# A change to a kernel

A Trainium2 kernel in raw Bass. Each change is traced through the code before it is run; then its result is given, and at the end why.

## The inputs

From the reference program:

~~~python
kernel_name = 'mk_xattn_ffn_d1_seqx_r2_a7a5c8'
~~~

The reference program's inputs, by name, type and shape:

~~~text
x: float32 [2, 2048, 512]
ctx_1024: float32 [2, 154, 512]
L0_xattn_Wq: float32 [512, 512]
L0_xattn_bq: float32 [512]
L0_xattn_Wk: float32 [512, 512]
L0_xattn_bk: float32 [512]
L0_xattn_Wv: float32 [512, 512]
L0_xattn_bv: float32 [512]
L0_xattn_Wo: float32 [512, 512]
L0_xattn_bo: float32 [512]
L0_ffn_wqkv: float32 [2, 512, 1536]
L0_ffn_q_scale: float32 [2, 64]
L0_ffn_k_scale: float32 [2, 64]
L0_ffn_wo: float32 [2, 512, 512]
L0_ffn_ln_g: float32 [2, 512]
L0_ffn_ln_b: float32 [2, 512]
L0_ffn_w1: float32 [2, 512, 2730]
L0_ffn_b1: float32 [2, 2730]
L0_ffn_w2: float32 [2, 1365, 512]
L0_ffn_b2: float32 [2, 512]
~~~

## The kernel

This version passes the check below. Parts that the changes do not touch are left out, as marked.

~~~python
from contextlib import ExitStack
import numpy as np
import concourse.bass as bass
from concourse import mybir
F32 = mybir.dt.float32
F32R = mybir.dt.float32r
ACT = mybir.ActivationFunctionType
ALU = mybir.AluOpType
AX = mybir.AxisListType
P = 128
B, N, D = 2, 2048, 512
T = B * N
DC = D // P
# ... lines 14 to 18 left out
QW = QUAD * SC
QK = -(-QW // P)
DEPTH, HEADS, DH, WIN = 2, 8, 64, 256
HID = int(D * 4 * 2 / 3)
MC = -(-HID // P)
TAIL = HID - (MC - 1) * P
GT = 4
G = GT * P
NT = T // P
NG = T // G
NI = NT // 4
KEYS = 3 * P
# ... lines 31 to 42 left out
        self.before = l * self.count
# ... lines 44 to 60 left out
def build(nc, io):
# ... lines 62 to 73 left out
    ps = ctx.enter_context(nc.psum_tensor("banks", [P, 8, 512], F32))
# ... lines 75 to 78 left out
    with ExitStack() as shared:
        def sb(name, shape):
            return [shared.enter_context(nc.sbuf_tensor(f"{name}_{x}", shape, F32R)) for x in "hl"]
        keep = dict(wq=sb("wq", [P, DC, D]), wo=sb("xwo", [P, DC, D]),
                    k_bd=sb("k_bd", [P, DC, 2, SC]),
                    v_bd=sb("v_bd", [P, DC, QK, P]),
                    x_in=shared.enter_context(nc.sbuf_tensor("x_in", [P, XSLOTS, GT, D], F32)),
                    ld_x=[sem(f"x_ld{s}") for s in range(XSLOTS)])
        context_phase(nc, io, ps, ident, sem, dict(ctx_k=ctx_k, ctx_v=ctx_v),
                      neg_half, zero_row, consts_done, (y_late, z_late), keep)
# ... lines 89 to 98 left out
def context_phase(nc, io, ps, ident, sem, dram, neg_half, zero_row, consts_done,
# ... lines 100 to 102 left out
    pe_t, ac_t, dv_t = sem("c_pe_t"), sem("c_ac_t"), sem("c_dv_t")
# ... lines 104 to 107 left out
    with ExitStack() as st:
# ... lines 109 to 126 left out
        with nc.Block() as block:
# ... lines 128 to 169 left out
            def _(e):
# ... lines 171 to 176 left out
                e.wait_ge(dv_t, DC)
# ... lines 178 to 187 left out
                                            [x[:, k, :] for x in wv], k == 0, k == DC - 1)
                    last.then_inc(pe_v, 1)
            @block.scalar
            def _(e):
                def round_weights(n0, n1):
                    for n in range(n0, n1):
                        e.wait_ge(w_ld[n % w.slots], w.landed(n))
                        e.activation(w.hi(n), w.staged(n), ACT.Copy).then_inc(w_hi, 1)
                for c in range(DC):
                    e.wait_ge(pe_t, c + 1)
                    e.activation(cT[0][:, c, :], ps[:, c, 0:BSC], ACT.Copy).then_inc(ac_t, 1)
                round_weights(0, VALUES_W)
                e.wait_ge(ld_small, 32)
                for c in range(DC):
                    e.wait_ge(pe_k, c + 1)
                    e.activation(k_full[:, c, :], ps[:, 4 + c, 0:BSC], ACT.Identity, bias=bk[:, c:c + 1]).then_inc(ac_k, 1)
                e.wait_ge(ac_k, DC)
                e.activation(kT[0][:], k_full[:], ACT.Copy).then_inc(ac_kh, 1)
                round_weights(VALUES_W, QUERIES_W)
                for t in range(TT):
                    e.wait_ge(dv_vf, t + 1)
                    e.activation(v[0][:, t, :], v_full[:, t, :], ACT.Copy).then_inc(ac_v, 1)
                round_weights(QUERIES_W, w.count)
            @block.vector
            def _(e):
                def rest_of_weights(n0, n1):
                    for n in range(n0, n1):
                        e.wait_ge(w_hi, w.done(n + 1))
                        e.tensor_tensor(w.lo(n), w.staged(n), w.hi(n).bitcast(F32), ALU.subtract).then_inc(w_lo, 1)
                for c in range(DC):
                    e.wait_ge(ac_t, c + 1)
                    e.tensor_tensor(cT[1][:, c, :], ps[:, c, 0:BSC], cT[0][:, c, :].bitcast(F32), ALU.subtract).then_inc(dv_t, 1)
                rest_of_weights(0, VALUES_W)
                e.wait_ge(ld_small, 32)
                e.wait_ge(ac_kh, 1)
                e.tensor_tensor(kT[1][:], k_full[:], kT[0][:].bitcast(F32), ALU.subtract).then_inc(dv_k, 1)
                rest_of_weights(VALUES_W, QUERIES_W)
                for t in range(TT):
                    e.wait_ge(pe_v, t + 1)
                    e.tensor_tensor(v_full[:, t, :], ps[0:SCH, t, :], bv[:], ALU.add).then_inc(dv_vf, 1)
                    e.wait_ge(ac_v, t + 1)
                    e.tensor_tensor(v[1][:, t, :], v_full[:, t, :], v[0][:, t, :].bitcast(F32), ALU.subtract).then_inc(dv_v, 1)
                rest_of_weights(QUERIES_W, w.count)
def cross_phase(nc, io, ps, ident, sem, neg_half, dram, zero_row, keep):
    ld_small = sem("x_small")
    ld_k, ld_v = ([sem(f"x_ld_{x}{half}") for half in range(2)] for x in "kv")
    st_x1, st_y = sem("x_st_x1"), sem("x_st_y")
    dv_own, dv_ve, pl_rs, dv_xn, pl_xb = sem("x_dv_own"), sem("x_dv_ve"), sem("x_pl_rs"), sem("x_dv_xn"), sem("x_pl_xb")
    pe_x, ac_x, dv_x = sem("x_pe_x"), sem("x_ac_x"), sem("x_dv_x")
    pe_q, ac_q, dv_q = sem("x_pe_q"), sem("x_ac_q"), sem("x_dv_q")
    pe_s, dv_max, ac_exp, dv_rc, pl_p = sem("x_pe_s"), sem("x_dv_max"), sem("x_ac_exp"), sem("x_dv_rc"), sem("x_pl_p")
    pe_t, ac_t, dv_t = sem("x_pe_t"), sem("x_ac_t"), sem("x_dv_t")
    pe_o, ac_o, dv_o = sem("x_pe_o"), sem("x_ac_o"), sem("x_dv_o")
    pe_w, dv_x1, dv_y = sem("x_pe_w"), sem("x_dv_x1"), sem("x_dv_y")
    dv_vy, pl_ry = sem("x_dv_vy"), sem("x_pl_ry")
    NS = DC * GT
    NM = DC * QK
    SCALE = float(XD) ** -0.5
    V_BANK, TURNS = 6, 7
    rows_of = [min(P, QW - k * P) for k in range(QK)]
    segments = [(r, k, max(SC * r, P * k), min(SC * (r + 1), P * (k + 1)))
                for r in range(QUAD) for k in range(QK) if max(SC * r, P * k) < min(SC * (r + 1), P * (k + 1))]
    K_HALVES, V_HALVES = ((0, 2), (2, DC)), ((0, DC - 1), (DC - 1, DC))
# ... lines 251 to 256 stand in the diff
            return st.enter_context(nc.sbuf_tensor(name, shape, dt))
        bq = sb("bq_cols", [P, DC])
        bo = sb("bo_rows", [P, D])
        xn = sb("xn", [P, GT, D])
        stats, stats_y = sb("x_stats", [P, GT, 6]), sb("y_stats", [P, GT, 6])
        mv, mv_y = sb("x_mv", [P, GT, 2]), sb("y_mv", [P, GT, 2])
        ve, ve_y = sb("x_ve", [P, GT]), sb("y_ve", [P, GT])
        rs, rs_y = sb("x_rs", [P, GT]), sb("y_rs", [P, GT])
        xT = [sb(f"xT_{x}", [P, DC, G], F32R) for x in "hl"]
        qT = [sb(f"xqT_{x}", [P, DC, G], F32R) for x in "hl"]
        mx = sb("x_mx", [P, NS, QUAD])
        nmx = sb("x_nmx", [P, NS, QUAD])
        sm = sb("x_sm", [P, NS, QUAD])
        rc = sb("x_rc", [P, NS, QUAD])
        prob = sb("x_prob", [P, 2, GT, QW])
        pT = [sb(f"xpT_{x}", [P, QK, G], F32R) for x in "hl"]
        oT = [sb(f"xoT_{x}", [P, DC, G], F32R) for x in "hl"]
        y = sb("y0_t", [P, GT, D])
        k_dram = dram["ctx_k"].rearrange("r (c s) -> r c s", c=DC)
        class Group:
            def __init__(self, it, before, turn):
                self.it, self.before, self.turn = it, before, turn
                self.first, self.last = it == 0, it == NG - 1
            def slot(self, off):
                return (self.before + off) % XSLOTS
            def round(self, off):
                return self.turn + (self.before + off) // XSLOTS
            def row(self, e, off, late=0):
                return (self.it + off) * G + late
        def run(e, body):
            body(Group(0, 0, 0), None)
            for turn in range((NG - 2) // XSLOTS):
                for s in range(XSLOTS):
                    body(Group(turn * XSLOTS + (1 + s), 1 + s, turn), s)
            body(Group(NG - 1, NG - 1, 0), None)
        with nc.Block() as block:
            @block.sync
            def _(e):
                def rows(ap, r):
                    return ap[bass.ds(r, G), :].rearrange("(t p) d -> p t d", p=P)
                e.dma_start(bq[:], io["bq"]).then_inc(ld_small, 16)
                e.dma_start(bo[:], io["bo"].to_broadcast([P, D])).then_inc(ld_small, 16)
                def load_keys(b, half):
                    c = slice(*K_HALVES[half])
                    for part in range(2):
                        src = k_dram[(b * 2 + part) * P:(b * 2 + part + 1) * P]
                        for r in range(QUAD):
                            e.dma_start(k_bd[part][r * XD:(r + 1) * XD, c, r % 2, :].bitcast(F32),
                                        src[r * XD:(r + 1) * XD, c]).then_inc(ld_k[half], 16)
                def load_values(b, half):
                    c = slice(*V_HALVES[half])
                    for part in range(2):
                        src = dram["ctx_v"][(b * 2 + part) * SC:(b * 2 + part + 1) * SC, :].rearrange("s (c n) -> s c n", c=DC)
                        for r, k, f0, f1 in segments:
                            e.dma_start(v_bd[part][f0 - k * P:f1 - k * P, c, k, r * XD:(r + 1) * XD].bitcast(F32),
                                        src[f0 - r * SC:f1 - r * SC, c, r * XD:(r + 1) * XD]).then_inc(ld_v[half], 16)
                def store_before(g, it):
                    r, r_late = g.row(e, -1), g.row(e, -1, 1)
                    if it is g.it and not g.last:
                        src = rows(io["x"], (it + 2) % NG * G)
                    e.wait_ge(dv_x1, GT * it)
                    e.dma_start(rows(dram["x1"], r), x_in[:, g.slot(-1)]).then_inc(st_x1, 16)
                    e.wait_ge(dv_y, GT * it)
                    if it is g.it and not g.last:
                        e.wait_ge(st_x1, 16 * it)
                        e.dma_start(x_in[:, g.slot(2)], src).then_inc(ld_x[g.slot(2)], 16)
                    e.dma_start(rows(dram["y"], r), y[:]).then_inc(st_y, 16)
                    e.dma_start(rows(dram["late"], r_late), y[:, :, HALF:D]).then_inc(st_y, 16)
                def body(g, s):
                    if g.first:
                        return
                    if s == XSLOTS - 1:
                        e.wait_ge(pe_s, NS * g.it + GT * K_HALVES[0][1])
                        load_keys(1, 0)
                    store_before(g, g.it)
                    if s == XSLOTS - 1:
                        e.wait_ge(pe_s, NS * g.it + GT * K_HALVES[1][1])
                        load_keys(1, 1)
                        for half, (_, c1) in enumerate(V_HALVES):
                            e.wait_ge(pe_o, DC * g.it + c1)
                            load_values(1, half)
                for load in (load_keys, load_values):
                    for half in range(2):
                        load(0, half)
                run(e, body)
                store_before(Group(NG, NG, 0), NG)
                e.wait_ge(st_x1, 16 * NG)
                e.wait_ge(st_y, 32 * NG)
                for s in range(XSLOTS):
                    e.wait_ge(ld_x[s], 16 * len(range(s, NG + 1, XSLOTS)))
                e.dma_start(dram["late"][N:N + 1, :], zero_row[:]).then_inc(st_y, 16)
                e.wait_ge(st_y, 32 * NG + 16)
            @block.gpsimd
            def _(e):
                def root(it):
                    e.wait_ge(dv_ve, it + 1)
                    e.tensor_tensor(rs[:], ve[:], neg_half[:, 0:GT], ALU.pow).then_inc(pl_rs, 1)
                def root_y(it):
                    e.wait_ge(dv_vy, it + 1)
                    e.tensor_tensor(rs_y[:], ve_y[:], neg_half[:, 0:GT], ALU.pow).then_inc(pl_ry, 1)
                def divide(it, c, tt):
                    p4 = prob[:, c % 2, tt, :].rearrange("p (r s) -> p r s", r=QUAD)
                    e.wait_ge(dv_rc, NS * it + (GT * c + tt + 1))
                    e.tensor_tensor(p4, p4, rc[:, (GT * c + tt) % NS, :].rearrange("p (r o) -> p r o", o=1)
                                    .to_broadcast([P, QUAD, SC]), ALU.mult).then_inc(pl_p, 1)
                def add_bias(it, slot, tt):
                    e.wait_ge(dv_xn, GT * it + GT)
                    e.tensor_tensor(x_in[:, slot, tt, :], x_in[:, slot, tt, :], bo[:], ALU.add).then_inc(pl_xb, 1)
                def body(g, s):
                    for q in range(DC):
                        for k in range(GT):
                            if not (g.last and q == DC - 1):
                                divide(g.it, q + 1, k)
                            if q >= 2 and k < 2 and not g.last:
                                add_bias(g.it + 1, g.slot(1), 2 * (q - 2) + k)
                            if q == 0 and k == 0 and not (g.first or g.last):
                                root(g.it + 1)
                            if q == 1 and k == 1 and not g.first:
                                root_y(g.it - 1)
                root(0)
                root(1)
                e.wait_ge(ld_small, 32)
                for k in range(GT):
                    add_bias(0, 0, k)
                for k in range(GT):
                    divide(0, 0, k)
                run(e, body)
# ... lines 384 to 395 stand in the diff
                        last = split_matmul(e, ps[:, TURNS, :], [x[:, k, c * P:(c + 1) * P] for x in wq],
                                            [x[:, k, :] for x in xT], k == 0, k == DC - 1)
                    last.then_inc(pe_q, 1)
                def scores(it, c, tt):
                    n = GT * c + tt
                    if tt == 0:
                        e.wait_ge(dv_q, DC * it + (c + 1))
                    e.wait_ge(ac_exp, max(NS * it + (n - 1), 0))
                    for pair in range(2):
                        r = slice(64 * pair, 64 * pair + 64)
                        last = split_matmul(e, ps[:, 2 * (n % 2) + pair, 0:2 * SC],
# ... lines 407 to 419 stand in the diff
                    c, k = divmod(m, QK)
                    if k == 0:
                        e.wait_ge(dv_o, DC * it + c)
                    e.wait_ge(dv_t, NM * it + (m + 1))
                    last = split_matmul(e, ps[:, V_BANK, :], [x[0:rows_of[k], c % DC, k, :] for x in v_bd],
                                        [x[0:rows_of[k], k, :] for x in pT], k == 0, k == QK - 1)
                    if k == QK - 1:
                        last.then_inc(pe_o, 1)
                def project(tt, bank, free):
                    free()
                    for c in range(DC):
                        last = split_matmul(e, ps[:, bank, :], [x[:, c, tt * P:(tt + 1) * P] for x in oT],
                                            [x[:, c, :] for x in wo], c == 0, c == DC - 1)
                    last.then_inc(pe_w, 1)
                def body(g, s):
                    it = g.it
                    def q_out(n):
# ... lines 437 to 444 stand in the diff
                    for q in range(DC):
                        for k in range(QK):
# ... lines 447 to 467 stand in the diff
                                values(it, m - 2)
                                values(it, m - 1)
                            elif k >= 2:
                                if k == 2 and q in (0, DC - 1):
                                    reloaded(ld_v[q // (DC - 1)], V_LOADED)
                                values(it, m - 2)
                            if k == GT and not (g.last and q >= DC - 2):
                                if (q, s) == (DC - 2, XSLOTS - 1):
                                    e.wait_ge(ld_k[0], g.turn * K_LOADED + 2 * K_LOADED)
                                if q == 0:
                                    reloaded(ld_k[1], K_LOADED)
                                scores(it, q + 2, 0)
# ... lines 480 to 495 stand in the diff
                scores(0, 0, 0)
                scores(0, 0, 1)
                queries(1, nothing)
                scores(0, 0, 2)
                scores(0, 0, 3)
                scores(0, 1, 0)
                for half in ld_v:
                    e.wait_ge(half, V_LOADED)
                run(e, body)
                values(NG, -2)
                values(NG, -1)
                e.wait_ge(dv_o, DC * NG)
                for tt in range(GT):
                    project(tt, tt, nothing)
            @block.scalar
            def _(e):
                def hi_x(it, k, bank):
                    e.wait_ge(pe_x, DC * it + k + 1)
                    e.activation(xT[0][:, k, :], ps[:, bank, :], ACT.Copy).then_inc(ac_x, 1)
                def hi_q(it, c):
                    e.wait_ge(pe_q, DC * it + (c + 1))
                    e.activation(qT[0][:, c % DC, :], ps[:, TURNS, :], ACT.Identity, bias=bq[:, c % DC:c % DC + 1]).then_inc(ac_q, 1)
                def exps(it, c, tt):
                    n = (GT * c + tt) % NS
                    e.wait_ge(dv_max, NS * it + (GT * c + tt + 1))
                    for r in range(QUAD):
                        ins = e.activation(prob[:, c % 2, tt, r * SC:(r + 1) * SC],
# ... lines 523 to 532 stand in the diff
                def body(g, s):
                    it = g.it
                    for q in range(DC):
                        more = not (g.last and q == DC - 1)
                        for k in range(QK):
                            if k == 1 and not (g.first and q == 0):
# ... lines 539 to 548 stand in the diff
                                exps(it, q + 2, 0)
                for k in range(DC):
                    hi_x(0, k, k)
                e.wait_ge(ld_small, 32)
                hi_q(0, 0)
                exps(0, 0, 0)
                exps(0, 0, 1)
                hi_q(0, 1)
                exps(0, 0, 2)
                exps(0, 0, 3)
                exps(0, 1, 0)
                run(e, body)
                hi_o(NG, -1)
            @block.vector
            def _(e):
                own = [0, 0]
                def mark(ins):
                    ins.then_inc(dv_own, 1)
                    own[0] += 1
                def settle():
                    e.wait_ge(dv_own, own[1] + own[0])
                def moments(slot, times, tiles):
                    if 0 in tiles:
                        e.wait_ge(ld_x[slot], times * 16 + 16)
                    for tt in tiles:
                        ins = e.bn_stats(stats[:, tt, :], x_in[:, slot, tt, :])
                    if GT - 1 in tiles:
                        mark(ins)
                        settle()
                        for tt in range(GT):
                            mark(e.bn_aggr(mv[:, tt, :], stats[:, tt, :]))
                        settle()
                        e.tensor_scalar(ve[:].rearrange("p (t o) -> p t o", o=1), mv[:, :, 1:2], EPS, None, ALU.add).then_inc(dv_ve, 1)
                def normalise(it, slot, tiles):
                    e.wait_ge(pl_rs, it + 1)
                    for tt in tiles:
                        e.tensor_scalar(xn[:, tt, :], x_in[:, slot, tt, :], mv[:, tt, 0:1], rs[:, tt:tt + 1],
                                        ALU.subtract, ALU.mult).then_inc(dv_xn, 1)
                def lo_x(it, k, bank):
                    e.wait_ge(ac_x, DC * it + k + 1)
                    e.tensor_tensor(xT[1][:, k, :], ps[:, bank, :], xT[0][:, k, :].bitcast(F32), ALU.subtract).then_inc(dv_x, 1)
                def lo_q(it, c):
                    e.wait_ge(ac_q, DC * it + (c + 1))
                    e.scalar_tensor_tensor(out=qT[1][:, c % DC, :], in0=ps[:, TURNS, :], scalar=bq[:, c % DC:c % DC + 1],
                                           in1=qT[0][:, c % DC, :].bitcast(F32), op0=ALU.add, op1=ALU.subtract).then_inc(dv_q, 1)
                def maxima(it, c, tt):
                    n = (GT * c + tt) % NS
                    e.wait_ge(pe_s, NS * it + (GT * c + tt + 1))
                    b0 = 2 * (n % 2)
                    mark(e.tensor_reduce(mx[:, n, :].rearrange("p (a r) -> p a r", a=2),
                                         ps[:, b0:b0 + 2, 0:2 * SC].rearrange("p a (r s) -> p a r s", r=2), AX.X, ALU.max))
                    settle()
                    e.tensor_scalar(nmx[:, n, :], mx[:, n, :], -SCALE, None, ALU.mult).then_inc(dv_max, 1)
                def recip(it, c, tt):
# ... lines 603 to 612 stand in the diff
                    e.tensor_tensor(oT[1][:, c % DC, :], ps[:, V_BANK, :], oT[0][:, c % DC, :].bitcast(F32), ALU.subtract).then_inc(dv_o, 1)
                def add_x1(it, slot, tt, bank):
                    if tt == 0:
                        e.wait_ge(pl_xb, GT * it + GT)
                    e.wait_ge(pe_w, GT * it + (tt + 1))
                    e.tensor_tensor(x_in[:, slot, tt, :], ps[:, bank, :], x_in[:, slot, tt, :], ALU.add).then_inc(dv_x1, 1)
                def moments_y(it, slot, tt):
                    e.wait_ge(dv_x1, GT * it + (tt + 1))
                    mark(e.bn_stats(stats_y[:, tt, :], x_in[:, slot, tt, :]))
                    settle()
                    mark(e.bn_aggr(mv_y[:, tt, :], stats_y[:, tt, :]))
                    if tt == GT - 1:
                        settle()
                        e.tensor_scalar(ve_y[:].rearrange("p (t o) -> p t o", o=1), mv_y[:, :, 1:2], EPS, None, ALU.add).then_inc(dv_vy, 1)
                def finish(it, slot, tt):
                    if tt == 0:
                        e.wait_ge(pl_ry, it + 1)
                        e.wait_ge(st_y, 32 * it)
                    e.tensor_scalar(y[:, tt, :], x_in[:, slot, tt, :], mv_y[:, tt, 0:1], rs_y[:, tt:tt + 1],
                                    ALU.subtract, ALU.mult).then_inc(dv_y, 1)
                def body(g, s):
                    it, old = g.it, not g.first
                    own[0], own[1] = 0, OWN_BEFORE if g.first else OWN * it + (OWN_BEFORE + OWN_FIRST - OWN)
                    for q in range(DC):
# ... lines 637 to 643 stand in the diff
                                lo_q(it, q + 2)
                            if k < GT - 1 and more:
                                maxima(it, q + 1, k + 1)
                            if k == 1 and (q or old):
# ... lines 648 to 656 stand in the diff
                                normalise(it + 1, g.slot(1), (0, 1) if k == 1 else (2, 3))
                            if x1_of is not None and old:
                                moments_y(it - 1, g.slot(-1), x1_of)
                            if (q, k) == (1, 2) and old:
                                for tt in range(GT):
                                    finish(it - 1, g.slot(-1), tt)
                            if (q, k) in ((DC - 1, 2), (DC - 1, 4)) and not g.last:
                                moments(g.slot(2), g.round(2), (0, 1) if k == 2 else (2, 3))
                    assert g.last or own[0] == (OWN_FIRST if g.first else OWN), own[0]
                moments(0, 0, range(GT))
                normalise(0, 0, range(GT))
                for k in range(DC):
                    lo_x(0, k, k)
                moments(1, 0, range(GT))
                e.wait_ge(ld_small, 32)
                lo_q(0, 0)
                maxima(0, 0, 0)
                maxima(0, 0, 1)
                recip(0, 0, 0)
                lo_q(0, 1)
                maxima(0, 0, 2)
                recip(0, 0, 1)
                maxima(0, 0, 3)
                recip(0, 0, 2)
                recip(0, 0, 3)
                maxima(0, 1, 0)
                assert own[0] == OWN_BEFORE
                run(e, body)
                lo_o(NG, -1)
                slot = (NG - 1) % XSLOTS
                for tt in range(GT):
                    add_x1(NG - 1, slot, tt, tt)
                    moments_y(NG - 1, slot, tt)
                for tt in range(GT):
                    finish(NG - 1, slot, tt)
def attention_sems(sem):
    s = {n: [sem(f"a_{n}{u}") for u in range(4)] for n in ("ld_h", "ld_rot", "ld_y", "st")}
    for n in ("ld_small", "k_copy", "dv_own", "pe_h", "ac_h", "dv_h", "pe_qkv", "ac_sq", "dv_ssq", "pl_rn", "dv_norm",
              "pl_tab", "pl_m1", "pl_m2", "pl_rot", "ac_v", "dv_v", "pe_r", "ac_r", "dv_r", "pe_s", "dv_s", "ac_exp", "dv_rc", "dv_p",
              "pe_t", "ac_t", "dv_t", "pe_o", "ac_o", "dv_o", "pe_w", "dv_y"):
        s[n] = sem(f"a_{n}")
    s["w_ld"], s["w_hi"], s["w_lo"] = [sem(f"w_attn_ld{k}") for k in range(SLOTS["w_attn"])], sem("w_attn_hi"), sem("w_attn_lo")
    return s
def attention_phase(nc, io, ps, ident, s, neg_half, l, dram, zero_row):
    LH = NT * HEADS
    with ExitStack() as st:
        def sb(name, shape, dt=F32):
            return st.enter_context(nc.sbuf_tensor(f"{name}{l}", shape, dt))
        wqkv = [sb(f"wqkv_{x}", [P, DC, 3 * D], F32R) for x in "hl"]
        wo = [sb(f"wo_{x}", [P, DC, D], F32R) for x in "hl"]
        hT = [sb(f"hT_{x}", [P, DC, P], F32R) for x in "hl"]
        qT = [sb(f"qT_{x}", [P, 2, DC, P], F32R) for x in "hl"]
        kT = [sb(f"kT_{x}", [P, DC, 6, P], F32R) for x in "hl"]
        v = [sb(f"v_{x}", [P, 4, D], F32R) for x in "hl"]
        pT = [sb(f"pT_{x}", [P, 4, KEYS], F32R) for x in "hl"]
        oT = [sb(f"oT_{x}", [P, DC, P], F32R) for x in "hl"]
        h_in = sb("h_in", [P, 4, D])
        y_in = sb("y_in", [P, 4, D])
        rot = sb("rot", [P, 4, 4, DH])
        qk_scale = sb("qk_scale", [P, 4, DH])
        sq = sb("sq", [P, 2, D])
        ssq = sb("ssq", [P, 2, HEADS])
        rn = sb("rn", [P, 2, HEADS])
# ... lines 720 to 747 left out
        def turn(n):
            return (0, 1, 7)[n % 3]
        def bank_qkv(t, a):
            return turn(7 * t if a == 2 else 7 * t - 2 + a)
        def bank_h(t):
            return turn(7 * t - 6)
        def bank_y(t):
            return turn(7 * t + 16)
        def bank_r(t, a):
            return turn(7 * t + 3 + a)
        with nc.Block() as block:
# ... lines 759 to 862 left out
            def _(e):
# ... lines 864 to 871 left out
                def project(t, a):
                    if t >= NT:
                        return
                    e.wait_ge(s["dv_h"], nth(NT, t + 1))
                    if a == 0:
                        e.wait_ge(s["dv_y"], nth(NT, t - 2))
                    else:
                        e.wait_ge(s["dv_r"], nth(2 * NT, 2 * t - 1 if a == 1 else 2 * t))
                    for k in range(DC):
                        last = split_matmul(e, ps[:, bank_qkv(t, a), :], [x[:, k, :] for x in hT],
                                            [x[:, k, a * D:(a + 1) * D] for x in wqkv], k == 0, k == DC - 1)
                    last.then_inc(s["pe_qkv"], 1)
# ... lines 884 to 911 left out
                def transpose_p(t, h):
                    n = HEADS * t + h
                    e.wait_ge(s["dv_p"], nth(LH, n + 1))
                    e.wait_ge(s["dv_t"], nth(LH, n - 1))
                    for k in range(first_block(t), 3):
                        last = e.transpose(ps[:, 4 + h % 2, k * P:(k + 1) * P], prob[:, n % 4, k * P:(k + 1) * P], ident[:])
                    last.then_inc(s["pe_t"], 1)
                def values(t, h):
                    n = HEADS * t + h
                    e.wait_ge(s["dv_t"], nth(LH, n + 1))
# ... lines 922 to 925 left out
                    for k in range(first_block(t), 3):
                        slot = (t + 2 + k) % 4
                        last = split_matmul(e, ps[0:DH, O_BANK, (h % 4) * P:(h % 4 + 1) * P],
                                            [x[:, slot, h * DH:(h + 1) * DH] for x in v],
                                            [x[:, n % 4, k * P:(k + 1) * P] for x in pT], k == first_block(t), k == 2)
# ... lines 931 to 942 left out
                for a in range(3):
                    e.wait_ge(w_lo, w.done(DC * (a + 1)))
                    project(0, a)
                transpose_h(1)
                transpose_qk(0)
                project(1, 0)
                project(1, 1)
                scores(0, 0)
                for t in range(NT):
                    for p in range(4):
# ... lines 953 to 958 left out
                        if p == 0:
                            project(t + 1, 2)
                        elif p == 1:
                            transpose_h(t + 2)
                            output(t - 1)
                        elif p == 2:
                            transpose_qk(t + 1)
                            project(t + 2, 0)
                        else:
                            project(t + 2, 1)
# ... lines 969 to 972 left out
            def _(e):
                def round_weights(n0, n1):
                    for n in range(n0, n1):
                        e.wait_ge(w_ld[n % w.slots], w.landed(n))
                        e.activation(w.hi(n), w.staged(n), ACT.Copy).then_inc(w_hi, 1)
                def hi_h(t):
                    if t < NT:
                        e.wait_ge(s["pe_h"], nth(NT, t + 1))
                        e.activation(hT[0][:].rearrange("p c t -> p (c t)"), ps[:, bank_h(t), :], ACT.Copy).then_inc(s["ac_h"], 1)
# ... lines 982 to 985 left out
                def hi_v(t):
                    if t < NT:
                        e.wait_ge(s["pe_qkv"], nth(3 * NT, 3 * t + 3))
                        e.wait_ge(s["pe_o"], nth(LH, HEADS * (t - 1)))
                        e.activation(v[0][:, t % 4, :], ps[:, bank_qkv(t, 2), :], ACT.Copy).then_inc(s["ac_v"], 1)
                def hi_qk(t):
                    if t < NT:
                        for a in range(2):
# ... lines 994 to 1000 left out
                            e.activation(dst, ps[:, bank_r(t, a), :].rearrange("p (c t) -> p c t", c=DC), ACT.Copy).then_inc(s["ac_r"], 1)
# ... lines 1002 to 1010 left out
                def hi_p(t, h):
                    n = HEADS * t + h
                    e.wait_ge(s["pe_t"], nth(LH, n + 1))
                    e.wait_ge(s["pe_o"], nth(LH, n - 3))
                    e.activation(pT[0][:, n % 4, seen(t)], ps[:, 4 + h % 2, seen(t)], ACT.Copy).then_inc(s["ac_t"], 1)
                def hi_o(t, half):
# ... lines 1017 to 1021 left out
                    for odd in range(2):
                        src = ps[0:DH, O_BANK, :].rearrange("p (c o t) -> p c o t", c=2, o=2)[:, :, odd, :]
                        e.activation(oT[0][DH * odd:DH * odd + DH, 2 * half:2 * half + 2, :], src, ACT.Copy).then_inc(s["ac_o"], 1)
# ... lines 1025 to 1037 left out
                for t in range(NT):
                    for p in range(4):
                        if p == 0:
                            hi_o(t - 1, 1)
                        elif p == 2:
                            hi_o(t, 0)
                        hi_p(t, 2 * p)
                        hi_p(t, 2 * p + 1)
# ... lines 1046 to 1049 left out
                        elif p == 1:
                            hi_h(t + 2)
                        elif p == 2:
# ... lines 1053 to 1058 left out
            def _(e):
# ... lines 1060 to 1109 left out
                def lo_p(t, h):
                    n = HEADS * t + h
                    e.wait_ge(s["ac_t"], nth(LH, n + 1))
                    e.tensor_tensor(pT[1][:, n % 4, seen(t)], ps[:, 4 + h % 2, seen(t)], pT[0][:, n % 4, seen(t)].bitcast(F32),
                                    ALU.subtract).then_inc(s["dv_t"], 1)
# ... lines 1115 to 1147 left out
                for t in range(NT):
                    for p in range(4):
                        if p == 0:
                            norms(t + 1, 1)
                        elif p == 2:
                            residual(t - 1)
                        elif p == 3:
# ... lines 1155 to 1159 left out
                        elif p == 1:
                            lo_v(t + 1)
                        elif p == 2:
                            lo_o(t, 0)
                        lo_p(t, 2 * p)
                        lo_p(t, 2 * p + 1)
# ... lines 1166 to 1171 left out
                        elif p == 1:
                            lo_h(t + 2)
                        elif p == 2:
# ... lines 1175 to 1179 left out
def ffn_sems(sem):
    s = {n: sem(f"f_{n}") for n in (
        "ld_small", "ld_in", "ld_res", "st", "dv_own", "dv_ve", "pl_rs", "dv_z", "pe_x", "ac_x", "dv_xh", "dv_x",
# ... lines 1183 to 1185 left out
def ffn_phase(nc, io, ps, ident, s, neg_half, l, dram, zero_row):
    rows_of = [P] * (MC - 1) + [TAIL]
    cols = [[(x * HID + m * P, x * HID + m * P + rows_of[m]) for x in range(2)] for m in range(MC)]
    OWN = 1 + GT
    with ExitStack() as st:
# ... lines 1191 to 1230 left out
        with nc.Block() as block:
            @block.sync
            def _(e):
# ... lines 1234 to 1240 left out
                def load_in(g, behind):
                    a, b = rows(dram["src"], g)[:, :, 0:HALF], rows(dram["src_late"], g)
                    if behind is not None:
# ... lines 1244 to 1293 left out
            def _(e):
                def transpose_x(g, k, behind):
                    e.wait_ge(s["dv_z"], at(GT, g, GT))
                    if k >= 2:
                        e.wait_ge(s["ac_x"], at(DC, g, k - 1))
                    elif behind is not None:
                        e.wait_ge(s["dv_u"], at(MC, behind, MC - 1))
                    for tt in range(GT):
                        last = e.transpose(ps[:, 2 + k % 2, tt * P:(tt + 1) * P], h_in[:, tt, k * P:(k + 1) * P], ident[:])
                    last.then_inc(s["pe_x"], 1)
                def hidden(g, m):
                    if m == 0:
                        e.wait_ge(s["dv_x"], at(DC, g, DC))
# ... lines 1307 to 1309 left out
                    for x in range(2):
                        c = slice(*cols[m][x])
                        for k in range(DC):
                            last = split_matmul(e, ps[0:rows_of[m], 2 * (m % 2) + x, :], [y[:, k, c] for y in w1],
                                                [y[:, k, :] for y in xT], k == 0, k == DC - 1)
                        last.then_inc(s["pe_g" if x else "pe_a"], 1)
                def output(g, m):
# ... lines 1317 to 1321 left out
                    for tt in range(GT):
                        r = slice(0, rows_of[m])
# ... lines 1324 to 1344 left out
            def _(e):
                def round_weights(n0, n1):
                    for n in range(n0, n1):
                        e.wait_ge(w_ld[n % w.slots], w.landed(n))
                        e.activation(w.hi(n), w.staged(n), ACT.Copy).then_inc(w_hi, 1)
                e.wait_ge(s["ld_small"], 16 * SMALL * l + 16 * (SMALL - 1))
                def affine(g, k):
                    e.wait_ge(s["pe_x"], at(DC, g, k + 1))
                    e.wait_ge(s["dv_x"], at(DC, g, k - 1))
                    e.activation(x_full[:, k % 2, :], ps[:, 2 + k % 2, :], ACT.Identity, bias=lb[:, k:k + 1], scale=lg[:, k:k + 1]).then_inc(s["ac_x"], 1)
                def body(g):
                    for m in range(MC):
                        r = slice(0, rows_of[m])
# ... lines 1358 to 1364 left out
                        e.activation(u[0][r, m % 2, :], u_full[r, m % 2, :], ACT.Copy).then_inc(s["ac_u"], 1)
# ... lines 1366 to 1377 left out
            def _(e):
# ... lines 1379 to 1399 left out
                def split_x(g, k):
# ... lines 1401 to 1403 left out
                    e.tensor_tensor(xT[1][:, k, :], x_full[:, k % 2, :], xT[0][:, k, :].bitcast(F32), ALU.subtract).then_inc(s["dv_x"], 1)
                def body(g):
                    for m in range(MC):
                        r = slice(0, rows_of[m])
# ... lines 1408 to 1448 left out
def window_masks():
    q, k = np.arange(P)[:, None], np.arange(KEYS)[None, :] - 2 * P
    mask = np.where((k <= q) & (q <= k + WIN), np.float32(0), np.float32(MASKED)).astype(np.float32)
    first = np.repeat(mask[None, None, :, 0:2 * P], NI, 0).repeat(2, 1)
    for i in range(0, NI, NI // B):
        first[i, 0] = MASKED
        first[i, 1, :, 0:P] = MASKED
    return mask, np.ascontiguousarray(first.reshape(NI * 2 * P, 2 * P))
# ... lines 1457 to 1485 left out
~~~

## The check

Each version is built for the chip and then run in the instruction-level simulator with its race detector on. The run must end, and the outputs must be finite and agree with the reference within bounds. A version can fail by a data race, a semaphore race, a deadlock, NaN or inf, wrong values, a read of memory that it has not written, or a refusal by the build. The simulator fills memory that was never written with NaN and refuses most reads of bytes that still belong to an earlier tile. The race detector takes semaphore waits and drains, with what follows from them, as order. Queue order serves between TensorE's matmuls and transposes, except in the row-tile case below; on another engine it does not order a compute instruction's write after an earlier compute instruction's read, whatever the distance. It also counts as data races, when nothing orders them, two engines on one PSUM bank and 32-partition quadrant, reads included; two matmuls from different row tiles of one tiling mode into one bank and quadrant; and two Pool instructions in which different Q7 cores both read or both write the same 16 partitions, the cores being counted from each operand's start partition. A wait on an engine's compute instruction covers its earlier compute instructions. Most reads of SBUF or PSUM bytes last written under another tensor's name are refused, padding included.

## Change 1, to the kernel above

~~~diff
--- before.py
+++ after.py
@@ -251,6 +251,12 @@
     K_LOADED, V_LOADED = 16 * 2 * QUAD, 16 * 2 * len(segments)
     LEAD = 1 + GT
     OWN_BEFORE, OWN_FIRST, OWN = 2 * LEAD + GT + 1, LEAD + NS, LEAD + NS + 2 * GT
+    X_SLOT = {(1, 3): 0, (1, 4): 1, (2, 0): 2, (2, 1): 3}
+    def turn(q, k, x):
+        return QK * q + k + sum((a, b) < (q, k) for a, b in X_SLOT) + x
+    def in_turn(n):
+        return next((QK * q + k, X_SLOT[q, k] if x else None) for q in range(DC) for k in range(QK) for x in range(2)
+                    if (not x or (q, k) in X_SLOT) and turn(q, k, x) == n)
     wq, wo, k_bd, v_bd, x_in, ld_x = (keep[name] for name in ("wq", "wo", "k_bd", "v_bd", "x_in", "ld_x"))
     with ExitStack() as st:
         def sb(name, shape, dt=F32):
@@ -384,12 +390,23 @@
                 root_y(NG - 1)
             @block.tensor
             def _(e):
-                def transpose_x(it, k, bank, free):
+                def transpose_x(it, k, bank):
                     e.wait_ge(dv_xn, GT * it + GT)
-                    free()
                     for tt in range(GT):
                         last = e.transpose(ps[:, bank, tt * P:(tt + 1) * P], xn[:, tt, k * P:(k + 1) * P], ident[:])
                     last.then_inc(pe_x, 1)
+                def bank_of_turn(it, n, last_group):
+                    if last_group:
+                        e.wait_ge(dv_t, max(NM * it + n - 1, 0))
+                    elif n < 2:
+                        e.wait_ge(dv_t, max(NM * it + n - 1, 0))
+                    else:
+                        m, c = in_turn(n - 2)
+                        if c is None:
+                            e.wait_ge(dv_t, NM * it + m + 1)
+                        else:
+                            e.wait_ge(dv_x, DC * (it + 1) + c + 1)
+                    return 4 + n % 2
                 def queries(c, free):
                     free()
                     for k in range(DC):
@@ -407,13 +424,13 @@
                                             [x[r, c % DC, tt * P:(tt + 1) * P] for x in qT],
                                             [x[r, c % DC, :, :].rearrange("p a s -> p (a s)") for x in k_bd], True, True)
                     last.then_inc(pe_s, 1)
-                def transpose_p(it, m):
+                def transpose_p(it, m, last_group):
                     c, k = divmod(m, QK)
                     if k == 0:
                         e.wait_ge(pl_p, NS * it + GT * (c + 1))
-                    e.wait_ge(dv_t, max(NM * it + (m - 1), 0))
+                    bank = bank_of_turn(it, m if last_group else turn(c, k, 0), last_group)
                     for tt in range(GT):
-                        last = e.transpose(ps[0:rows_of[k], 4 + m % 2, tt * P:(tt + 1) * P],
+                        last = e.transpose(ps[0:rows_of[k], bank, tt * P:(tt + 1) * P],
                                            prob[:, c % 2, tt, k * P:k * P + rows_of[k]], ident[:])
                     last.then_inc(pe_t, 1)
                 def values(it, m):
@@ -437,8 +454,6 @@
                         return lambda: e.wait_ge(dv_q, DC * it + n)
                     def w_out(n):
                         return lambda: e.wait_ge(dv_x1, GT * it + (n - GT))
-                    def x_out(n):
-                        return lambda: e.wait_ge(dv_x, DC * it + (DC + n))
                     def reloaded(half, loaded):
                         if s == 0 or g.last:
                             e.wait_ge(half, 3 * loaded if g.last else g.turn * loaded + loaded)
@@ -447,21 +462,18 @@
                             m = QK * q + k
                             if k < GT - 1 and not (g.last and q == DC - 1):
                                 scores(it, q + 1, k + 1)
-                            transpose_p(it, m)
+                            transpose_p(it, m, g.last)
+                            if (q, k) in X_SLOT and not g.last:
+                                transpose_x(it + 1, X_SLOT[q, k], bank_of_turn(it, turn(q, k, 1), False))
                             if (q, k) == (0, 1):
                                 queries(2, q_out(2))
-                            elif (q, k) == (0, 3) and not g.first:
-                                project(1, TURNS, w_out(1))
-                            elif (q, k) == (0, 4) and not g.first:
-                                project(2, TURNS, w_out(2))
                             elif (q, k) == (1, 0) and not g.first:
                                 project(3, TURNS, w_out(3))
                             elif (q, k) == (1, 2):
                                 queries(3, q_out(3) if g.first else w_out(4))
-                            elif (q, k) == (2, 1) and not g.last:
-                                transpose_x(it + 1, 3, TURNS, x_out(3))
                             elif (q, k) == (2, 2) and not g.last:
-                                queries(0, x_out(4))
+                                e.wait_ge(dv_x, DC * it + 2 * DC)
+                                queries(0, q_out(4))
                             elif (q, k) == (3, 2) and not g.last:
                                 queries(1, q_out(5))
                             if k == 0 and not (g.first and q == 0):
@@ -480,16 +492,12 @@
                             if (q, k) == (0, 2) and not g.first:
                                 e.wait_ge(dv_o, DC * it)
                                 project(0, TURNS, q_out(3))
-                            elif (q, k) == (1, 3) and not g.last:
-                                transpose_x(it + 1, 0, TURNS, q_out(4))
-                            elif (q, k) == (1, 4) and not g.last:
-                                transpose_x(it + 1, 1, TURNS, x_out(1))
-                            elif (q, k) == (2, 0) and not g.last:
-                                transpose_x(it + 1, 2, TURNS, x_out(2))
+                            elif (q, k) in ((0, 3), (0, 4)) and not g.first:
+                                project(k - 2, TURNS, w_out(k - 2))
                 def nothing():
                     pass
                 for k in range(DC):
-                    transpose_x(0, k, k, nothing)
+                    transpose_x(0, k, k)
                 queries(0, lambda: e.wait_ge(dv_x, DC))
                 for half in ld_k:
                     e.wait_ge(half, K_LOADED)
@@ -523,10 +531,10 @@
                                            ps[:, 2 * (n % 2) + r // 2, (r % 2) * SC:(r % 2 + 1) * SC], ACT.Exp,
                                            bias=nmx[:, n, r:r + 1], scale=SCALE, accum_out=sm[:, n, r:r + 1])
                     ins.then_inc(ac_exp, 1)
-                def hi_p(it, m):
+                def hi_p(it, m, bank):
                     k = m % QK
                     e.wait_ge(pe_t, NM * it + m + 1)
-                    e.activation(pT[0][0:rows_of[k], k, :], ps[0:rows_of[k], 4 + m % 2, :], ACT.Copy).then_inc(ac_t, 1)
+                    e.activation(pT[0][0:rows_of[k], k, :], ps[0:rows_of[k], bank, :], ACT.Copy).then_inc(ac_t, 1)
                 def hi_o(it, c):
                     e.wait_ge(pe_o, DC * it + (c + 1))
                     e.activation(oT[0][:, c % DC, :], ps[:, V_BANK, :], ACT.Copy).then_inc(ac_o, 1)
@@ -539,10 +547,9 @@
                                 hi_o(it, q - 1)
                             if k == (2 if q == 0 else 3) and (q < 2 or not g.last):
                                 hi_q(it, q + 2)
-                            hi_p(it, QK * q + k)
-                            x_of = {(1, 3): 0, (1, 4): 1, (2, 0): 2, (2, 1): 3}.get((q, k))
-                            if x_of is not None and not g.last:
-                                hi_x(it + 1, x_of, TURNS)
+                            hi_p(it, QK * q + k, 4 + (QK * q + k if g.last else turn(q, k, 0)) % 2)
+                            if (q, k) in X_SLOT and not g.last:
+                                hi_x(it + 1, X_SLOT[q, k], 4 + turn(q, k, 1) % 2)
                             if k < GT - 1 and more:
                                 exps(it, q + 1, k + 1)
                             if k == GT and not (g.last and q >= DC - 2):
@@ -603,10 +610,10 @@
                     n = (GT * c + tt) % NS
                     e.wait_ge(ac_exp, NS * it + (GT * c + tt + 1))
                     e.reciprocal(rc[:, n, :], sm[:, n, :]).then_inc(dv_rc, 1)
-                def lo_p(it, m):
+                def lo_p(it, m, bank):
                     k = m % QK
                     e.wait_ge(ac_t, NM * it + m + 1)
-                    e.tensor_tensor(pT[1][0:rows_of[k], k, :], ps[0:rows_of[k], 4 + m % 2, :],
+                    e.tensor_tensor(pT[1][0:rows_of[k], k, :], ps[0:rows_of[k], bank, :],
                                     pT[0][0:rows_of[k], k, :].bitcast(F32), ALU.subtract).then_inc(dv_t, 1)
                 def lo_o(it, c):
                     e.wait_ge(ac_o, DC * it + (c + 1))
@@ -637,7 +644,6 @@
                         more = not (g.last and q == DC - 1)
                         for k in range(QK):
                             x1_of = {(0, 3): 0, (0, 4): 1, (1, 0): 2, (1, 1): 3}.get((q, k))
-                            x_of = {(1, 3): 0, (1, 4): 1, (2, 0): 2, (2, 1): 3}.get((q, k))
                             if x1_of is not None and old:
                                 add_x1(it - 1, g.slot(-1), x1_of, TURNS)
                             if k == (2 if q == 0 else 3) and (q < 2 or not g.last):
@@ -648,9 +654,9 @@
                                 lo_o(it, q - 1)
                             if k < GT and more:
                                 recip(it, q + 1, k)
-                            lo_p(it, QK * q + k)
-                            if x_of is not None and not g.last:
-                                lo_x(it + 1, x_of, TURNS)
+                            lo_p(it, QK * q + k, 4 + (QK * q + k if g.last else turn(q, k, 0)) % 2)
+                            if (q, k) in X_SLOT and not g.last:
+                                lo_x(it + 1, X_SLOT[q, k], 4 + turn(q, k, 1) % 2)
                             if k == GT and not (g.last and q >= DC - 2):
                                 maxima(it, q + 2, 0)
                             if (q, k) in ((0, 1), (0, 2)) and not g.last:
~~~

### Trace

1. The diff, hunk by hunk.
 - Constants: `X_SLOT`, `turn`, `in_turn` are added as Python helpers.
 - PE: `transpose_x` loses `free`. `bank_of_turn` chooses bank 4 or 5 and waits on `dv_t` or `dv_x`. `transpose_p` takes its bank from it.
 - PE body: `x_out` goes. The x transposes move from bank 7 (`TURNS`) to banks 4/5, right after `transpose_p`. `queries(0)` now waits on `dv_x` and `q_out(4)`. `project(1)` and `project(2)` move later within steps (0,3) and (0,4).
 - Prologue: `transpose_x(0, k, k)`.
 - ACT and DVE: `hi_p`, `lo_p`, `hi_x`, `lo_x` take computed banks. The old `x_of` tables go.

2. Sizes. `k == GT` occurs within `range(QK)`, and the pattern `values(it, m - 2)`, `values(it, m - 1)` with the tail `values(NG, -2)`, `values(NG, -1)` fits QK = 5, so NM = 20. DC = 4, NG = 8. The line giving SC is left out.
 Turn numbers by hand: (0,0)..(0,4) are 0..4. (1,0),(1,1),(1,2) are 5,6,7. (1,3) is 8 with x 9. (1,4) is 9+1 = 10 with x 11. (2,0) is 12 with x 13. (2,1) is 14 with x 15. (2,2),(2,3),(2,4) are 16,17,18. (3,0)..(3,4) are 19..23. Every number from 0 to 23 occurs once, so `next(...)` always finds exactly one entry.

3. Does some name shadow `turn`? `run` has a local loop variable `turn`, and `Group.__init__` has a parameter of that name. Both are local to their own functions and neither calls the helper. The bodies use `g.turn`, an attribute. No printed use of `x_of` or `x_out` remains. `q_out` is still defined above its uses.

4. Is each bank free before a PE write? Take a middle group, it = 3.
 - n=0: wait `dv_t` >= 59. Count 59 is m=18 of group 2, at (3,3), turn 22, bank 4. Turn 0 uses bank 4.
 - n=1: wait 60, m=19, turn 23, bank 5.
 - Turn 9 (x, c=0): `in_turn(7)` is m=7, wait 68.
 - Turn 10: `in_turn(8)` is m=8, wait 69.
 - Turn 11: `in_turn(9)` is c=0, wait `dv_x` >= 4*4+1 = 17. `lo_x(4, 0)` raises it to 17.
 - Turns 13, 15, 17: `dv_x` >= 18, 19, 20. Turn 17 is `transpose_p` (2,3), which takes bank 5 from x c=3.
 - Turns 12, 14, 16, 18: m=9,10,11,12, all bank 4. Turn 19: `in_turn(17)` is m=13, bank 5. Turn 23: `in_turn(21)` is m=17.
 Each wait names the DVE reader of the previous occupant. That reader waited on `ac_t` or `ac_x`, so the ACT read is covered too.

5. Group edges. Group 0, n=0: `max(-1, 0)` is 0, with no earlier use of banks 4/5 in this phase; the x prologue uses banks 0..3, and `queries(0, ...)` waits `dv_x` >= DC before any score writes there. Group 7 has no x, so the bank is 4 + m%2 and the wait 140+m-1. For m=0 that is 139, turn 22 of group 6, bank 4. The other engines compute `QK * q + k if g.last else turn(q, k, 0)`, the same parity. The parenthesis encloses the conditional before `% 2`, so 4 is added in both cases.

6. Can two engines be on one bank? ACT reads turn n only after `pe_t` or `pe_x` of turn n, which PE issued after DVE finished turn n-2. DVE reads turn n only after ACT. While bank 5 holds x, bank 4 holds p. No unordered pair shows.

7. The removed `q_out(4)` before x transpose 0 also held `hi_x` back from overwriting `xT` while `queries(3)` reads it. Is that lost? PE issues `queries(3)` at (1,2) and `transpose_x(it + 1, 0, ...)` at (1,3). `hi_x` waits `e.wait_ge(pe_x, DC * it + k + 1)`. The Trainium skill's TensorE page says matmuls complete in program order, and a wait on a compute instruction covers the engine's earlier compute instructions, so the `xT` reads are done. `lo_x` follows through `ac_x`. The earlier DVE read of `xT[0]` is covered since PE waited for all of that group's `dv_x` before its queries.

8. Bank 7. Sequence: `queries(2)`, projects 0..3, `queries(3)`, `queries(0)`, `queries(1)`. At (2,2) `q_out(4)` waits `dv_q` >= 4it+4, which is `lo_q(it, 3)`, the last reader. The separate `dv_x` >= 4it+8 covers all four `lo_x` of the next group, the data `queries(0)` reads. `queries(1)` waits for `lo_q(it, 4)`. This closes.

9. The moved projects. (0,3) gives `project(1, TURNS, w_out(1))`, wait `dv_x1` >= 4it-3, raised by `add_x1(…, 0)` at the head of DVE (0,3). (0,4) gives `project(2)` with 4it-2, `add_x1` 1 at the head of DVE (0,4), which needs only `project(1)`. (1,0) `project(3)` needs `add_x1` 2, which needs `project(2)`, already issued.
 Could `hi_o(it, 0)` overwrite `oT` first? It needs `pe_o` from `values(it, 4)`, m-1 of step (1,0), after `project(3)`. At (0,4) only `values(it, 2)` is issued. PE completion order then protects `oT`.

10. Deadlock, steps (1,3) to (2,2). PE (1,3): turn 8 needs m=6, x 9 needs m=7, from DVE (1,1) and (1,2). PE (1,4): m=8 and x c=0, from DVE (1,3), whose `lo_q(it, 3)` needs `queries(3)` from PE (1,2). PE (2,0): m=9 and c=1, DVE (1,4), both before `maxima(it, 3, 0)` there. PE (2,1): m=10 and c=2, DVE (2,0); `maxima(it, 3, 1)` ahead of them needs scores issued at PE (2,0) before the transposes. PE (2,2): m=11 and c=3, DVE (2,1); its `lo_o(it, 1)` needs `values(it, 9)`, issued in PE (2,0).
 At (0,4) `scores(it, 2, 0)` now precedes `project(2)`, and needs `lo_q(it, 2)` from DVE (0,2). No wait points forward.

11. Other buffers. `xn`: `normalise(it + 1)` at (0,1) overwrites it after `lo_x(it, 3)` on the same DVE, which followed `pe_x` for the last reader. `dv_xn` >= 4(it+1)+4 is met at (0,2). `pT` slot k: `values(m-5)` is issued before `transpose_p(m)`, and `hi_p` waits `pe_t`. `scores(it, 3, 0)` waits on its own `dv_q` count, so it did not rely on the removed wait. The `dv_own` marks are unchanged, so the `own[0]` assertion still counts the same.

12. Legality: transposes still write fp32 from SBUF to one PSUM bank of 512 columns. A 128-row x transpose in a bank that held fewer rows is read only after being fully written, and a later p turn reads only `rows_of[k]` rows. Nothing accumulates in banks 4/5.

13. Weighing: no fault was found. The riskiest new access is the x transpose sharing bank 5 with the probability transposes, above all turn 17 over x c=3, closed by `e.wait_ge(dv_x, DC * (it + 1) + c + 1)`. Next is the `xT` overwrite after the dropped wait, closed by `hi_x` waiting on `pe_x`. The forecast is a pass.

Verdict before the run: it passes the check (chance of passing: 93 in 100).

### Result

The version passed the check.

## Why change 1 passed

A near version failed with a data race:

~~~text
RaceCondition: Single-core race (core 0)
WRITE(xoT_h) without proper synchronization with prior op READ(xoT_h) which is PE instruction #601, but this WRITE is only synchronized with PE instructions through #599.
Prior Instruction I-1565 :  PE Matmult out=[dt.float32@banks_set+3584:[[4096, 128], [1, 512]]] in=[dt.float32r@xwo_l_set:[[2048, 128], [1, 512]], dt.float32r@xoT_h_set+384:[[2048, 128], [1, 128]]] start_tensor_calc=False stop_tensor_calc=False tile_size=(128, 128) tile_position=(0, 0) 
[cut]
~~~

From that version to this one:

~~~diff
--- before.py
+++ after.py
@@ -468,4 +468,6 @@
                             if (q, k) == (0, 1):
                                 queries(2, q_out(2))
+                            elif (q, k) == (1, 0) and not g.first:
+                                project(3, TURNS, w_out(3))
                             elif (q, k) == (1, 2):
                                 queries(3, q_out(3) if g.first else w_out(4))
@@ -491,7 +493,6 @@
                                 e.wait_ge(dv_o, DC * it)
                                 project(0, TURNS, q_out(3))
-                            elif (q, k) in ((0, 3), (0, 4), (1, 0)) and not g.first:
-                                tt = {(0, 3): 1, (0, 4): 2, (1, 0): 3}[q, k]
-                                project(tt, TURNS, w_out(tt))
+                            elif (q, k) in ((0, 3), (0, 4)) and not g.first:
+                                project(k - 2, TURNS, w_out(k - 2))
                 def nothing():
                     pass
~~~

The easiest break is moving the projections after the `values` calls. The changed code moves only `project(1, ...)` and `project(2, ...)`, at (0,3) and (0,4). There the latest values call is `values(it, 2)`, which does not raise `pe_o`. At (1,0) the queue issues `values(it, 3)` and `values(it, 4)`, and the second has k == QK - 1, so it runs `last.then_inc(pe_o, 1)`. `hi_o(it, 0)` waits for that count and then overwrites `oT[0]`. The line `project(3, TURNS, w_out(3))` stands ahead of those calls, so the `pe_o` wait also covers its reads.

The near version issued `project(3, ...)` after them. The message fits: the prior read is a PE Matmult on `xoT_h_set+384`, which is tt = 3, into `banks_set+3584`, which is bank 7. The write is synchronized only through PE #599, while the read is #601. The writer is not named; it is likely `hi_o`. The deciding rule is the check's: a wait on an engine's compute instruction covers its earlier compute instructions, not later ones.

The shared banks 4 and 5 hold because `bank_of_turn` waits for the DVE reader two turns back, through `dv_t` or `dv_x`.

On a chip. No chip run of this version is shown, and a pass in the simulator leaves that open.

The trace in hindsight. Step 9 decided it: it put `values(it, 4)` after `project(3)` and only `values(it, 2)` at (0,4), exactly the order that the near version broke. Step 13 ranks the bank 5 sharing and the `xT` overwrite as riskiest and leaves out `oT`, where the near run failed, though step 9 had closed it. Recounting group 3 gives 59, 60, 68, 69 and `dv_x` 17 to 20, and group 7 gives 139, as written. Step 2 rests on QK = 5, inferred because the line for SC is left out. The pass settles, for the simulator, the doubts on banks 4 and 5, `xT` and deadlock.

To carry over. When matmuls that read a buffer move on the TensorE queue, find the increment that releases that buffer's next writer and check that every such read is still issued before it, since the wait covers only earlier instructions.
